# Rotary embedding of the attention block: Q/K row layout, table loads, projections, and tile pools resized to match

A Trainium2 kernel in Tile, reviewed for correctness before it was run.

## The reference

~~~python
import numpy as np
import jax
import jax.numpy as jnp
def _softmax(x, axis=-1):
    return jax.nn.softmax(x, axis=axis)
def _gelu(x):
    return jax.nn.gelu(x, approximate=True)
def _silu(x):
    return jax.nn.silu(x)
def _sigmoid(x):
    return jax.nn.sigmoid(x)
def _layernorm(x, axis=-1, eps=1e-05):
    m = jnp.mean(x, axis=axis, keepdims=True)
    v = jnp.var(x, axis=axis, keepdims=True)
    return (x - m) / jnp.sqrt(v + eps)
def _scatter_add(tgt, idx, src, axis=0):
    return tgt.at[idx].add(src)
def _segment_sum(src, seg, n):
    return jax.ops.segment_sum(src, seg, n)
kernel_name = 'mk_seq_postln_d1_jaxref_r8_a663a2'
def setup_inputs(seed: int=0):
    np.random.seed(seed)
    _w = jnp.asarray
    def _L0_attn_setup():
        import jax, jax.numpy as jnp
        import numpy as np
        BATCH, SEQ, EMBED = (8, 128, 256)
        HEADS, LATENT = (16, 64)
        HEAD_DIM = EMBED // HEADS
        NOPE = HEAD_DIM // 4
        ROPE_D = HEAD_DIM - NOPE
        THETA = 10000.0
        def _rope_tables(seq_len):
            freqs = 1.0 / THETA ** (jnp.arange(0, ROPE_D, 2, dtype=jnp.float32) / ROPE_D)
            emb = jnp.arange(seq_len, dtype=jnp.float32)[:, None] * freqs[None, :]
            return (jnp.cos(emb), jnp.sin(emb))
        def _apply_rope(x, cos, sin):
            xe, xo = (x[..., ::2], x[..., 1::2])
            return jnp.concatenate([xe * cos - xo * sin, xo * cos + xe * sin], axis=-1)
        key = jax.random.key(seed)
        ks = jax.random.split(key, 5)
        x = jax.random.normal(ks[0], (BATCH, SEQ, EMBED), jnp.float32)
        Wq = jax.random.normal(ks[1], (EMBED, EMBED), jnp.float32) * 0.02
        Wkv_down = jax.random.normal(ks[2], (EMBED, LATENT), jnp.float32) * 0.02
        Wk_up = jax.random.normal(ks[3], (LATENT, EMBED), jnp.float32) * 0.02
        Wv_up = jax.random.normal(ks[4], (LATENT, EMBED), jnp.float32) * 0.02
        return {'x': x, 'Wq': Wq, 'Wkv_down': Wkv_down, 'Wk_up': Wk_up, 'Wv_up': Wv_up}
    _L0_attn_in = _L0_attn_setup()
    def _L0_ffn_setup():
        import jax, jax.numpy as jnp
        import numpy as np
        DIM = 256
        INTER = 176
        N_EXPERTS = 16
        TOP_K = 2
        N_SHARED = 2
        SHARED_INTER = N_SHARED * INTER
        def _swiglu(t, wa, wb, wo):
            h = jax.nn.silu(t @ wa.T) * (t @ wb.T)
            return h @ wo.T
        key = jax.random.key(seed)
        ks = jax.random.split(key, 9)
        s = 0.02
        return {'x': jax.random.normal(ks[0], (4, 256, DIM), dtype=jnp.float32), 'gate_w': jax.random.normal(ks[1], (N_EXPERTS, DIM), dtype=jnp.float32) * s, 'w1': jax.random.normal(ks[2], (N_EXPERTS, INTER, DIM), dtype=jnp.float32) * s, 'w2': jax.random.normal(ks[3], (N_EXPERTS, DIM, INTER), dtype=jnp.float32) * s, 'w3': jax.random.normal(ks[4], (N_EXPERTS, INTER, DIM), dtype=jnp.float32) * s, 'sw1': jax.random.normal(ks[5], (SHARED_INTER, DIM), dtype=jnp.float32) * s, 'sw2': jax.random.normal(ks[6], (DIM, SHARED_INTER), dtype=jnp.float32) * s, 'sw3': jax.random.normal(ks[7], (SHARED_INTER, DIM), dtype=jnp.float32) * s}
    _L0_ffn_in = _L0_ffn_setup()
    _d = {'L0_attn_x': _L0_attn_in['x'], 'L0_attn_Wq': _L0_attn_in['Wq'], 'L0_attn_Wkv_down': _L0_attn_in['Wkv_down'], 'L0_attn_Wk_up': _L0_attn_in['Wk_up'], 'L0_attn_Wv_up': _L0_attn_in['Wv_up'], 'L0_ffn_gate_w': _L0_ffn_in['gate_w'], 'L0_ffn_w1': _L0_ffn_in['w1'], 'L0_ffn_w2': _L0_ffn_in['w2'], 'L0_ffn_w3': _L0_ffn_in['w3'], 'L0_ffn_sw1': _L0_ffn_in['sw1'], 'L0_ffn_sw2': _L0_ffn_in['sw2'], 'L0_ffn_sw3': _L0_ffn_in['sw3']}
    _x0 = _d['L0_attn_x']
    _d['L0_attn_x'] = jax.random.normal(jax.random.fold_in(jax.random.key(seed), 1), (1, 2048, 256), dtype=_x0.dtype)
    del _x0
    return _d
def reference(L0_attn_x, L0_attn_Wq, L0_attn_Wkv_down, L0_attn_Wk_up, L0_attn_Wv_up, L0_ffn_gate_w, L0_ffn_w1, L0_ffn_w2, L0_ffn_w3, L0_ffn_sw1, L0_ffn_sw2, L0_ffn_sw3):
    def _L0_attn_ref(x, Wq, Wkv_down, Wk_up, Wv_up):
        import jax, jax.numpy as jnp
        import numpy as np
        BATCH, SEQ, EMBED = (8, 128, 256)
        HEADS, LATENT = (16, 64)
        HEAD_DIM = EMBED // HEADS
        NOPE = HEAD_DIM // 4
        ROPE_D = HEAD_DIM - NOPE
        THETA = 10000.0
        def _rope_tables(seq_len):
            freqs = 1.0 / THETA ** (jnp.arange(0, ROPE_D, 2, dtype=jnp.float32) / ROPE_D)
            emb = jnp.arange(seq_len, dtype=jnp.float32)[:, None] * freqs[None, :]
            return (jnp.cos(emb), jnp.sin(emb))
        def _apply_rope(x, cos, sin):
            xe, xo = (x[..., ::2], x[..., 1::2])
            return jnp.concatenate([xe * cos - xo * sin, xo * cos + xe * sin], axis=-1)
        B, S, E = x.shape
        q = (x @ Wq).reshape(B, S, HEADS, HEAD_DIM).transpose(0, 2, 1, 3)
        q_nope, q_rope = (q[..., :NOPE], q[..., NOPE:])
        c_kv = x @ Wkv_down
        k = (c_kv @ Wk_up).reshape(B, S, HEADS, HEAD_DIM).transpose(0, 2, 1, 3)
        v = (c_kv @ Wv_up).reshape(B, S, HEADS, HEAD_DIM).transpose(0, 2, 1, 3)
        k_nope, k_rope = (k[..., :NOPE], k[..., NOPE:])
        cos, sin = _rope_tables(S)
        q_rope = _apply_rope(q_rope, cos, sin)
        k_rope = _apply_rope(k_rope, cos, sin)
        qf = jnp.concatenate([q_nope, q_rope], axis=-1)
        kf = jnp.concatenate([k_nope, k_rope], axis=-1)
        scale = jnp.float32(1.0 / np.sqrt(HEAD_DIM))
        scores = jnp.einsum('bhqd,bhkd->bhqk', qf, kf) * scale
        causal = jnp.triu(jnp.ones((S, S), dtype=bool), k=1)
        scores = jnp.where(causal, -jnp.inf, scores)
        weights = jax.nn.softmax(scores, axis=-1)
        out = jnp.einsum('bhqk,bhkd->bhqd', weights, v)
        return out.transpose(0, 2, 1, 3).reshape(B, S, E)
    def _L0_ffn_ref(x, gate_w, w1, w2, w3, sw1, sw2, sw3):
        import jax, jax.numpy as jnp
        import numpy as np
        DIM = 256
        INTER = 176
        N_EXPERTS = 16
        TOP_K = 2
        N_SHARED = 2
        SHARED_INTER = N_SHARED * INTER
        def _swiglu(t, wa, wb, wo):
            h = jax.nn.silu(t @ wa.T) * (t @ wb.T)
            return h @ wo.T
        shape = x.shape
        t = x.reshape(-1, DIM)
        scores = jax.nn.softmax(t @ gate_w.T, axis=-1)
        weights, indices = jax.lax.top_k(scores, TOP_K)
        y = jnp.zeros_like(t)
        for e in range(N_EXPERTS):
            w_e = jnp.sum(jnp.where(indices == e, weights, 0.0), axis=-1)
            y = y + _swiglu(t, w1[e], w3[e], w2[e]) * w_e[:, None]
        z = _swiglu(t, sw1, sw3, sw2)
        return (y + z).reshape(shape)
    x = L0_attn_x
    x = _layernorm(x + _L0_attn_ref(x, L0_attn_Wq, L0_attn_Wkv_down, L0_attn_Wk_up, L0_attn_Wv_up), axis=-1)
    x = _layernorm(x + _L0_ffn_ref(x, L0_ffn_gate_w, L0_ffn_w1, L0_ffn_w2, L0_ffn_w3, L0_ffn_sw1, L0_ffn_sw2, L0_ffn_sw3), axis=-1)
    return x
_drawn_inputs = setup_inputs
def setup_inputs(seed=0):
    import zlib
    import numpy as np
    out = dict(_drawn_inputs(seed))
    spreads = {}
    factors = {'L0_attn_Wq': 8.0,
     'L0_attn_Wkv_down': 8.0,
     'L0_attn_Wk_up': 8.0,
     'L0_attn_Wv_up': 8.0,
     'L0_ffn_gate_w': 8.0,
     'L0_ffn_w1': 8.0,
     'L0_ffn_w2': 8.0,
     'L0_ffn_w3': 8.0,
     'L0_ffn_sw1': 2.893,
     'L0_ffn_sw2': 2.868,
     'L0_ffn_sw3': 2.863}
    for name, (base, spread) in spreads.items():
        noise = np.random.default_rng([zlib.crc32(name.encode()), seed]).standard_normal(out[name].shape)
        drawn = base * np.exp(spread * noise) if base else spread * noise
        out[name] = jnp.asarray(drawn.astype(out[name].dtype))
    for name, factor in factors.items():
        out[name] = (out[name] * factor).astype(out[name].dtype)
    return out
~~~

## The kernel before

This version passed the check below.

~~~python
from contextlib import ExitStack
import numpy as np
import concourse.bass as bass
import concourse.tile as tile
from concourse import mybir
from concourse._compat import with_exitstack
from concourse.masks import make_identity
F32 = mybir.dt.float32
AF = mybir.ActivationFunctionType
ALU = mybir.AluOpType
AX = mybir.AxisListType
PSUM = bass.MemoryType.PSUM
P = 128
S, E = 2048, 256
H, HD, LAT = 16, 16, 64
NOPE, RD = 4, 12
G = 4
PAD = 32
ONE = HD
CH = 512
NCH = S // CH
NEXP, INTER, SHARED = 16, 176, 352
NF = NEXP * INTER
FTOT = NF + SHARED
HK = INTER // 2
SCH = [(0, P), (P, P), (2 * P, SHARED - 2 * P)]
NSC = len(SCH)
TT = S // P
NBLK = (2 * S - NEXP) // P + NEXP
SLOTS = NBLK * P
LEAD = 19
SCALE = 0.25
EPS = 1e-5
NEG = -1.0e30
@with_exitstack
def block_kernel(
    ctx: ExitStack,
    tc: tile.TileContext,
    x: bass.AP,
    wq: bass.AP,
    wkd: bass.AP,
    wk: bass.AP,
    wv: bass.AP,
    rope: bass.AP,
    gate: bass.AP,
    w1: bass.AP,
    w3: bass.AP,
    w2: bass.AP,
    out: bass.AP,
):
    nc = tc.nc
    const = ctx.enter_context(tc.tile_pool(name="const", bufs=1))
    ident = const.tile([P, P], F32, tag="ident", name="ident")
    make_identity(nc, ident)
    qmask = const.tile([P, P], F32, tag="qmask", name="qmask")
    nc.gpsimd.memset(qmask, 0.0)
    nc.gpsimd.affine_select(
        out=qmask, in_=qmask, pattern=[[-1, P]], base=0, channel_multiplier=1,
        compare_op=ALU.is_ge, fill=NEG,
    )
    eps = const.tile([P, 1], F32, tag="eps", name="eps")
    nc.gpsimd.memset(eps, EPS)
    gw = const.tile([P, 2, NEXP], F32, tag="gw", name="gw")
    rank = const.tile([P, NEXP], F32, tag="rank", name="rank")
    nc.gpsimd.iota(
        rank, pattern=[[-1, NEXP]], base=NEXP, channel_multiplier=0,
        allow_small_or_imprecise_dtypes=True,
    )
    mv = const.tile([P, S // P, 2], F32, tag="mv", name="mv")
    xr = [const.tile([P, 4, E], F32, tag=f"xr{c}", name=f"xr{c}") for c in range(NCH)]
    w13 = const.tile([P, 2, NEXP, 2 * INTER], F32, tag="w13", name="w13")
    sw1 = const.tile([P, 2, SHARED], F32, tag="sw1", name="sw1")
    sw3 = const.tile([P, 2, SHARED], F32, tag="sw3", name="sw3")
    sw2 = const.tile([P, NSC, E], F32, tag="sw2", name="sw2")
    dram = ctx.enter_context(tc.tile_pool(name="dram", bufs=1, space=bass.MemoryType.DRAM))
    xg = dram.tile([SLOTS, E], F32, tag="xg", name="xg")
    yg = dram.tile([SLOTS, E], F32, tag="yg", name="yg")
    with ExitStack() as att:
        ap1 = att.enter_context(tc.tile_pool(name="ap1", bufs=1))
        kv = att.enter_context(tc.tile_pool(name="kv", bufs=8))
        wk2 = att.enter_context(tc.tile_pool(name="wk2", bufs=2))
        wk3 = att.enter_context(tc.tile_pool(name="wk3", bufs=3))
        wkp = att.enter_context(tc.tile_pool(name="wkp", bufs=9))
        ps_sc = att.enter_context(tc.tile_pool(name="ps_sc", bufs=7, space=PSUM))
        ps_av = att.enter_context(tc.tile_pool(name="ps_av", bufs=1, space=PSUM))
        wqs = ap1.tile([P, 2, 2, G * P], F32, tag="wqs", name="wqs")
        wkds = ap1.tile([P, 2, LAT], F32, tag="wkds", name="wkds")
        wks = ap1.tile([LAT + 1, 2, G * P], F32, tag="wks", name="wks")
        wvs = ap1.tile([LAT + 1, G * P], F32, tag="wvs", name="wvs")
        cs = ap1.tile([P, 2, S], F32, tag="cs", name="cs")
        xT = [ap1.tile([P, 2, CH], F32, tag=f"xT{c}", name=f"xT{c}") for c in range(NCH)]
        ckv = [ap1.tile([LAT + 1, CH], F32, tag=f"ckv{c}", name=f"ckv{c}") for c in range(NCH)]
        def load_x(c):
            nc.sync.dma_start(
                out=xr[c], in_=x[c * CH : (c + 1) * CH, :].rearrange("(t p) e -> p t e", p=P)
            )
        load_x(0)
        nc.sync.dma_start(out=wkds, in_=wkd.rearrange("(k p) l -> p k l", p=P))
        nc.sync.dma_start(out=wqs, in_=wq.rearrange("(k p) a m -> p k a m", p=P))
        nc.sync.dma_start(out=wks, in_=wk)
        nc.sync.dma_start(out=wvs, in_=wv)
        for j in range(4):
            nc.sync.dma_start(out=cs[PAD * j : PAD * (j + 1)], in_=rope)
        for c in range(1, NCH):
            load_x(c)
        nc.sync.dma_start(out=gw, in_=gate.rearrange("(k p) n -> p k n", p=P))
        for j, w in ((0, w1), (1, w3)):
            for k in range(2):
                nc.sync.dma_start(
                    out=w13[:, k, :, j * INTER : (j + 1) * INTER],
                    in_=w[k * P : (k + 1) * P, :NF].rearrange("p (n f) -> p n f", f=INTER),
                )
            nc.sync.dma_start(
                out=(sw1, sw3)[j], in_=w[:, NF:].rearrange("(k p) f -> p k f", p=P)
            )
        for i, (o, m) in enumerate(SCH):
            nc.sync.dma_start(out=sw2[:m, i, :], in_=w2[NF + o : NF + o + m, :])
        zero = ap1.tile([P, E], F32, tag="zero", name="zero")
        nc.gpsimd.memset(zero, 0.0)
        for b in range(NBLK):
            nc.sync.dma_start(out=xg[b * P : (b + 1) * P, :], in_=zero)
        qs, ks, vs, qa, pm, avs = {}, {}, {}, {}, {}, {}
        def pe(op, *args, **kw):
            tc.keep_in_program_order(op(*args, **kw))
        def matmul(*args, **kw):
            pe(nc.tensor.matmul, *args, **kw)
        def transpose(*args):
            pe(nc.tensor.transpose, *args)
        def bank(name):
            return ps_sc.tile([P, CH], F32, tag="sc", name=name)
        def prologue(c):
            for k in range(2):
                pt = bank(f"pt{c}_{k}")
                for t in range(4):
                    transpose(pt[:, t * P : (t + 1) * P], xr[c][:, t, k * P : (k + 1) * P], ident)
                nc.scalar.copy(xT[c][:, k, :], pt)
            nc.gpsimd.memset(ckv[c][LAT : LAT + 1, :], 1.0)
            pc = bank(f"pc{c}")
            for k in range(2):
                matmul(
                    pc[:LAT, :], lhsT=wkds[:, k, :], rhs=xT[c][:, k, :],
                    start=(k == 0), stop=(k == 1),
                )
            nc.scalar.copy(ckv[c][:LAT, :], pc[:LAT, :])
        def rotated(pss, c, pool, tag, name):
            tmp = wk2.tile([P, 2, CH], F32, tag="rot", name=f"rot_{name}")
            for a in range(2):
                nc.vector.tensor_tensor(
                    tmp[:, a, :], pss[a], cs[:, a, c * CH : (c + 1) * CH], ALU.mult
                )
            r = pool.tile([P, CH], F32, tag=tag, name=name)
            nc.gpsimd.tensor_tensor(r, tmp[:, 0, :], tmp[:, 1, :], ALU.add)
            return r
        def project_k(g, c):
            pk = [bank(f"pk{g}_{c}_{a}") for a in range(2)]
            for a in range(2):
                matmul(
                    pk[a], lhsT=wks[:, a, g * P : (g + 1) * P], rhs=ckv[c],
                    start=True, stop=True,
                )
            ks[g, c] = rotated(pk, c, kv, "k", f"k{g}_{c}")
        def project_q(g, c):
            pq = [bank(f"pq{g}_{c}_{a}") for a in range(2)]
            for a in range(2):
                for k in range(2):
                    matmul(
                        pq[a], lhsT=wqs[:, k, a, g * P : (g + 1) * P], rhs=xT[c][:, k, :],
                        start=(k == 0), stop=(k == 1),
                    )
            qs[g, c] = rotated(pq, c, wk3, "q", f"q{g}_{c}")
        def project_v(g, c):
            pv = bank(f"pv{g}_{c}")
            for b in range(4):
                matmul(
                    pv[:, b * P : (b + 1) * P], lhsT=ckv[c][:, b * P : (b + 1) * P],
                    rhs=wvs[:, g * P : (g + 1) * P], start=True, stop=True,
                )
            vs[g, c] = kv.tile([P, CH], F32, tag="v", name=f"v{g}_{c}")
            nc.scalar.copy(vs[g, c], pv)
        class Maxima:
            def __init__(self, g, c, t, kc):
                self.g, self.c, self.t, self.kc = g, c, t, kc
                self.n = CH if kc < c else (t + 1) * P
                if (g, c) not in pm:
                    pm[g, c] = wk3.tile([P, 4, 4, NCH], F32, tag="pm", name=f"pm{g}_{c}")
            def products(self, heads):
                g, c, t, kc, n = self.g, self.c, self.t, self.kc, self.n
                self.ps = {}
                for j in heads:
                    r = PAD * j
                    self.ps[j] = bank(f"m{g}_{c}_{t}_{kc}_{j}")
                    matmul(
                        self.ps[j][:, :n], lhsT=qs[g, c][r : r + PAD, t * P : (t + 1) * P],
                        rhs=ks[g, kc][r : r + PAD, :n], start=True, stop=True,
                    )
            def reductions(self):
                t, kc = self.t, self.kc
                for j, ps in self.ps.items():
                    if kc == self.c:
                        diag = ps[:, t * P : (t + 1) * P]
                        nc.vector.tensor_tensor(diag, diag, qmask, ALU.add)
                    nc.vector.tensor_reduce(
                        pm[self.g, self.c][:, t, j, kc : kc + 1], ps[:, : self.n], AX.X, ALU.max
                    )
        def negated(g, c):
            nm = wk2.tile([P, 4, 4, PAD], F32, tag="nm", name=f"nm{g}_{c}")
            nc.gpsimd.memset(nm, 0.0)
            nc.vector.tensor_reduce(
                nm[:, :, :, ONE], pm[g, c][:, :, :, : c + 1], AX.X, ALU.max, negate=True
            )
            return nm
        def shift(g, c, nm):
            pn = bank(f"pn{g}_{c}")
            for t in range(4):
                transpose(
                    pn[:, t * P : (t + 1) * P], nm[:, t].rearrange("p h d -> p (h d)"), ident
                )
            qa[g, c] = wk3.tile([P, CH], F32, tag="qa", name=f"qa{g}_{c}")
            nc.vector.tensor_tensor(qa[g, c], qs[g, c], pn, ALU.add)
        class Weighted:
            def __init__(self, g, c, kb):
                self.g, self.c, self.kb = g, c, kb
                self.n0 = max(0, kb - 4 * c) * P
                self.pr = {}
            def products(self, heads):
                g, c, kb, n0 = self.g, self.c, self.kb, self.n0
                self.ps = {}
                for j in heads:
                    r = PAD * j
                    self.ps[j] = bank(f"s{g}_{c}_{kb}_{j}")
                    matmul(
                        self.ps[j][:, n0:],
                        lhsT=ks[g, kb // 4][r : r + PAD, (kb % 4) * P : (kb % 4 + 1) * P],
                        rhs=qa[g, c][r : r + PAD, n0:], start=True, stop=True,
                    )
            def exponentials(self):
                g, c, kb, n0 = self.g, self.c, self.kb, self.n0
                for j, ps in self.ps.items():
                    pr = wkp.tile([P, CH], F32, tag="pr", name=f"p{g}_{c}_{kb}_{j}")
                    nc.scalar.activation(pr[:, n0:], ps[:, n0:], AF.Exp, scale=SCALE)
                    if kb >= 4 * c:
                        diag = pr[:, n0 : n0 + P]
                        nc.gpsimd.affine_select(
                            out=diag, in_=diag, pattern=[[1, P]], base=0, channel_multiplier=-1,
                            compare_op=ALU.is_ge, fill=0.0,
                        )
                    self.pr[j] = pr
            def values(self, half):
                g, c, kb, n0 = self.g, self.c, self.kb, self.n0
                mid = (n0 + CH) // 2 if kb and n0 < 2 * P else CH
                a, b = ((n0, mid), (mid, CH))[half]
                last = 4 * c + 3
                if kb == 0 and half == 0:
                    avs[g, c] = ps_av.tile([P, CH], F32, tag="av", name=f"av{g}_{c}")
                if a < b:
                    for j in range(4):
                        r = PAD * j
                        o = (kb % 4) * P + r
                        matmul(
                            avs[g, c][r : r + PAD, a:b], lhsT=vs[g, kb // 4][:, o : o + PAD],
                            rhs=self.pr[j][:, a:b], start=(kb == 0), stop=(kb == last),
                        )
                if kb == last and half == 1:
                    av = wk2.tile([P, CH], F32, tag="avs", name=f"avs{g}_{c}")
                    nc.scalar.copy(av, avs[g, c])
                    avs[g, c] = av
        def finish(g, c):
            po = ps_sc.tile([P, 4, 4, PAD], F32, tag="sc", name=f"po{g}_{c}")
            for t in range(4):
                transpose(
                    po[:, t].rearrange("p h d -> p (h d)"), avs[g, c][:, t * P : (t + 1) * P], ident
                )
            rs = wk2.tile([P, 4, 4, 1], F32, tag="rs", name=f"rs{g}_{c}")
            nc.vector.reciprocal(rs, po[:, :, :, ONE : ONE + 1])
            oh = wk2.tile([P, 4, 4, HD], F32, tag="oh", name=f"oh{g}_{c}")
            nc.vector.tensor_tensor(oh, po[:, :, :, :HD], rs.to_broadcast([P, 4, 4, HD]), ALU.mult)
            xg = xr[c][:, :, g * 4 * HD : (g + 1) * 4 * HD]
            nc.gpsimd.tensor_tensor(xg, xg, oh.rearrange("p t h d -> p t (h d)"), ALU.add)
            if g == G - 1:
                for t in range(4):
                    st = wk2.tile([P, 6], F32, tag="st", name=f"st{c}_{t}")
                    nc.vector.bn_stats(st, xr[c][:, t, :])
                    nc.vector.bn_aggr(mv[:, 4 * c + t, :], st)
        phases = [(g, c) for g in range(G) for c in reversed(range(NCH))]
        ahead = [(g, c, t, kc) for g, c in phases for t in range(4) for kc in range(c + 1)]
        behind = [(g, c, kb) for g, c in phases for kb in range(4 * c + 4)]
        per = len(ahead) // G
        at = {}
        def put(step, what):
            at.setdefault(step, []).append(what)
        for g in range(G):
            o = g * per
            for u, c in ((8, 2), (20, 1), (30, 0)):
                put(o + u, lambda g=g, c=c: project_q(g, c))
            for c, u in enumerate((2, 5, 11, 13)):
                put(o + u, lambda g=g, c=c: project_v(g, c))
            if g + 1 < G:
                for c, u in enumerate((16, 22, 26, 28)):
                    put(o + u, lambda g=g, c=c: project_k(g + 1, c))
                put(o + 33, lambda g=g: project_q(g + 1, NCH - 1))
        for i, (g, c, t, kc) in enumerate(ahead):
            if i + 1 == len(ahead) or ahead[i + 1][:2] != (g, c):
                def late(i=i, g=g, c=c):
                    nm = negated(g, c)
                    put(i + 2, lambda: shift(g, c, nm))
                put(i, late)
        for i, (g, c, kb) in enumerate(behind):
            if kb == 4 * c + 3:
                put(i + LEAD + 3, lambda g=g, c=c: finish(g, c))
        for c in range(NCH):
            prologue(c)
        for c in range(NCH):
            project_k(0, c)
        project_q(0, NCH - 1)
        before = None
        for step in range(len(behind) + LEAD + 4):
            m = Maxima(*ahead[step]) if step < len(ahead) else None
            i = step - LEAD
            s = Weighted(*behind[i]) if 0 <= i < len(behind) else None
            for half in range(2):
                if m:
                    m.products((0, 1) if half == 0 else (2, 3))
                if s:
                    s.products((2, 3) if half == 0 else (0, 1))
                if m:
                    m.reductions()
                if s:
                    s.exponentials()
                if before:
                    before.values(half)
            before = s
            for what in at.pop(step, ()):
                what()
    fp1 = ctx.enter_context(tc.tile_pool(name="fp1", bufs=1))
    fp2 = ctx.enter_context(tc.tile_pool(name="fp2", bufs=2))
    fp3 = ctx.enter_context(tc.tile_pool(name="fp3", bufs=3))
    fp4 = ctx.enter_context(tc.tile_pool(name="fp4", bufs=4))
    ps_a = ctx.enter_context(tc.tile_pool(name="ps_a", bufs=2, space=PSUM))
    w2r = fp1.tile([HK, 2, NEXP, E], F32, tag="w2r", name="w2r")
    for j in range(2):
        nc.sync.dma_start(
            out=w2r[:, j],
            in_=w2[:NF, :].rearrange("(n j q) e -> j q n e", j=2, q=HK)[j],
        )
    before = fp1.tile([P, P], F32, tag="before", name="before")
    nc.gpsimd.memset(before, 1.0)
    nc.gpsimd.affine_select(
        out=before, in_=before, pattern=[[1, P]], base=0, channel_multiplier=-1,
        compare_op=ALU.is_gt, fill=0.0,
    )
    ones = fp1.tile([P, P], F32, tag="ones", name="ones")
    nc.gpsimd.memset(ones, 1.0)
    blocks = fp1.tile([1, NBLK], F32, tag="blocks", name="blocks")
    nc.gpsimd.iota(
        blocks, pattern=[[1, NBLK]], base=0, channel_multiplier=0,
        allow_small_or_imprecise_dtypes=True,
    )
    rstd = fp1.tile([P, TT], F32, tag="rstd", name="rstd")
    nc.scalar.activation(rstd, mv[:, :, 1], AF.Sqrt, bias=eps)
    nc.vector.reciprocal(rstd, rstd)
    x1T = {}
    hot = fp1.tile([P, 2, TT, NEXP], F32, tag="hot", name="hot")
    gates = fp1.tile([P, 2, TT], F32, tag="gates", name="gates")
    both = fp1.tile([P, TT, NEXP], F32, tag="both", name="both")
    def prepare(c):
        for t in range(4):
            i = 4 * c + t
            nc.vector.tensor_scalar(
                xr[c][:, t, :], xr[c][:, t, :], mv[:, i, 0:1], rstd[:, i : i + 1],
                ALU.subtract, ALU.mult,
            )
        x1T[c] = fp1.tile([P, 2, CH], F32, tag=f"x1T{c}", name=f"x1T{c}")
        for k in range(2):
            pt = ps_a.tile([P, CH], F32, tag="h", name=f"pt1_{c}_{k}")
            for t in range(4):
                nc.tensor.transpose(
                    pt[:, t * P : (t + 1) * P], xr[c][:, t, k * P : (k + 1) * P], ident
                )
            nc.scalar.copy(x1T[c][:, k, :], pt)
        lg = ps_a.tile([P, 4, NEXP], F32, tag="y", name=f"lg{c}")
        for t in range(4):
            for k in range(2):
                nc.tensor.matmul(
                    lg[:, t, :], lhsT=x1T[c][:, k, t * P : (t + 1) * P], rhs=gw[:, k, :],
                    start=(k == 0), stop=(k == 1),
                )
        def small(tag, last=NEXP):
            return fp2.tile([P, 4, last], F32, tag=tag, name=f"{tag}_{c}")
        def wide(a):
            return a.to_broadcast([P, 4, NEXP])
        ranks = rank.unsqueeze(1).to_broadcast([P, 4, NEXP])
        top = small("top", 1)
        nc.vector.tensor_reduce(top[:, :, 0], lg, AX.X, ALU.max)
        pr = small("pr")
        nc.vector.tensor_tensor(pr, lg, wide(top), ALU.subtract)
        nc.scalar.activation(pr, pr, AF.Exp)
        tot = small("tot", 1)
        nc.vector.tensor_reduce(tot[:, :, 0], pr, AX.X, ALU.add)
        nc.vector.reciprocal(tot, tot)
        nc.vector.tensor_tensor(pr, pr, wide(tot), ALU.mult)
        tiles = slice(4 * c, 4 * c + 4)
        def first_of_largest(of, j):
            best = gates[:, j, tiles].unsqueeze(2)
            nc.vector.tensor_reduce(best[:, :, 0], of, AX.X, ALU.max)
            hit = small(f"hit{j}")
            nc.vector.tensor_tensor(hit, of, wide(best), ALU.is_equal)
            nc.vector.tensor_tensor(hit, hit, ranks, ALU.mult)
            at = small(f"at{j}", 1)
            nc.vector.tensor_reduce(at[:, :, 0], hit, AX.X, ALU.max)
            nc.vector.tensor_tensor(hot[:, j, tiles, :], ranks, wide(at), ALU.is_equal)
        first_of_largest(pr, 0)
        rest = small("rest")
        nc.vector.scalar_tensor_tensor(
            rest, hot[:, 0, tiles, :], -2.0, pr, ALU.mult, ALU.add
        )
        first_of_largest(rest, 1)
        nc.vector.tensor_tensor(
            both[:, tiles, :], hot[:, 0, tiles, :], hot[:, 1, tiles, :], ALU.add
        )
    def shared(c, z):
        hs = []
        for i, (o, m) in enumerate(SCH):
            pss = []
            for w in (sw1, sw3):
                ph = ps_a.tile([P, CH], F32, tag="h", name=f"h{c}_{i}")
                for k in range(2):
                    nc.tensor.matmul(
                        ph[:m, :], lhsT=w[:, k, o : o + m], rhs=x1T[c][:, k, :],
                        start=(k == 0), stop=(k == 1),
                    )
                pss.append(ph)
            u = fp2.tile([P, CH], F32, tag="u", name=f"u{c}_{i}")
            nc.scalar.activation(u[:m, :], pss[0][:m, :], AF.Silu)
            h = fp4.tile([P, CH], F32, tag="h", name=f"sh{c}_{i}")
            nc.vector.tensor_tensor(h[:m, :], u[:m, :], pss[1][:m, :], ALU.mult)
            hs.append(h)
        for half in range(2):
            pz = ps_a.tile([P, 2, E], F32, tag="y", name=f"pz{c}_{half}")
            for t in range(2):
                o = (2 * half + t) * P
                for i, (_, m) in enumerate(SCH):
                    nc.tensor.matmul(
                        pz[:, t, :], lhsT=hs[i][:m, o : o + P], rhs=sw2[:m, i, :],
                        start=(i == 0), stop=(i == NSC - 1),
                    )
            nc.vector.tensor_tensor(
                z[:, 4 * c + 2 * half : 4 * c + 2 * half + 2, :], pz,
                xr[c][:, 2 * half : 2 * half + 2, :], ALU.add,
            )
    def slots():
        flat = both.rearrange("p t n -> p (t n)")
        pr = ps_a.tile([P, TT, NEXP], F32, tag="h", name="pr_before")
        nc.tensor.matmul(
            pr.rearrange("p t n -> p (t n)"), lhsT=before, rhs=flat, start=True, stop=True
        )
        pt = ps_a.tile([P, TT, NEXP], F32, tag="h", name="pt_all")
        nc.tensor.matmul(
            pt.rearrange("p t n -> p (t n)"), lhsT=ones, rhs=flat, start=True, stop=True
        )
        def running(a, n, name):
            step = 1
            while step < n:
                b = fp1.tile(list(a.shape), F32, tag=f"{name}{step}", name=f"{name}{step}")
                nc.vector.tensor_copy(b[:, :step], a[:, :step])
                nc.vector.tensor_tensor(b[:, step:], a[:, step:], a[:, : n - step], ALU.add)
                a, step = b, 2 * step
            return a
        here = fp1.tile([P, TT, NEXP], F32, tag="here", name="here")
        nc.vector.tensor_copy(here, pt)
        upto = running(here, TT, "upto")
        count = upto[:, TT - 1, :]
        whole = fp1.tile([P, NEXP], mybir.dt.int32, tag="whole", name="whole")
        nc.vector.tensor_scalar(whole, count, float(P - 1), None, ALU.add)
        nc.vector.tensor_scalar(whole, whole, 7, None, ALU.logical_shift_right)
        nb = fp1.tile([P, NEXP], F32, tag="nb", name="nb")
        nc.vector.tensor_copy(nb, whole)
        end = running(nb, NEXP, "end")
        start = fp1.tile([P, NEXP], F32, tag="start", name="start")
        nc.vector.tensor_tensor(start, end, nb, ALU.subtract)
        base = fp1.tile([P, TT, NEXP], F32, tag="base", name="base")
        nc.vector.tensor_tensor(base, upto, here, ALU.subtract)
        nc.vector.tensor_tensor(base, base, pr, ALU.add)
        nc.vector.scalar_tensor_tensor(
            base, start.unsqueeze(1).to_broadcast([P, TT, NEXP]), float(P), base,
            ALU.mult, ALU.add,
        )
        slot = fp1.tile([P, 2, TT], mybir.dt.int32, tag="slot", name="slot")
        for j in range(2):
            of = fp2.tile([P, TT, NEXP], F32, tag="of", name=f"of{j}")
            nc.vector.tensor_tensor(of, base, hot[:, j], ALU.mult)
            fs = fp2.tile([P, TT], F32, tag="fs", name=f"fs{j}")
            nc.vector.tensor_reduce(fs, of, AX.X, ALU.add)
            nc.vector.tensor_copy(slot[:, j], fs)
        past = fp1.tile([1, NBLK, NEXP], F32, tag="past", name="past")
        nc.vector.tensor_tensor(
            past, end[0:1].unsqueeze(1).to_broadcast([1, NBLK, NEXP]),
            blocks.unsqueeze(2).to_broadcast([1, NBLK, NEXP]), ALU.is_le,
        )
        owner = fp1.tile([1, NBLK], F32, tag="owner", name="owner")
        nc.vector.tensor_reduce(owner, past, AX.X, ALU.add)
        own = fp1.tile([1, NBLK], mybir.dt.int32, tag="own", name="own")
        nc.vector.tensor_scalar(own, owner, float(NEXP - 1), None, ALU.min)
        return slot, own
    def dispatch(slot):
        for i in range(TT):
            for j in range(2):
                nc.gpsimd.indirect_dma_start(
                    out=xg[:, :],
                    out_offset=bass.IndirectOffsetOnAxis(ap=slot[:, j, i : i + 1], axis=0),
                    in_=xr[i // 4][:, i % 4, :], in_offset=None,
                )
    def load_block(b):
        xb = fp4.tile([P, E], F32, tag="xb", name=f"xb{b}")
        nc.sync.dma_start(out=xb, in_=xg[b * P : (b + 1) * P, :])
        return xb
    def routed(b, xb, own):
        e = nc.values_load(
            own[0:1, b : b + 1], engines=[mybir.EngineType.PE], min_val=0, max_val=NEXP - 1,
            skip_runtime_bounds_check_because="a count of experts, held below their number",
        )
        px = ps_a.tile([P, 2, P], F32, tag="t", name=f"px{b}")
        for k in range(2):
            nc.tensor.transpose(px[:, k, :], xb[:, k * P : (k + 1) * P], ident)
        xbT = fp3.tile([P, 2, P], F32, tag="xbT", name=f"xbT{b}")
        nc.vector.tensor_copy(xbT, px)
        ph = ps_a.tile([P, 2 * INTER], F32, tag="h", name=f"ph{b}")
        for k in range(2):
            nc.tensor.matmul(
                ph, lhsT=xbT[:, k, :],
                rhs=w13[:, k].rearrange("p n f -> p (n f)")[
                    :, bass.ds(e * (2 * INTER), 2 * INTER)
                ],
                start=(k == 0), stop=(k == 1),
            )
        u = fp2.tile([P, INTER], F32, tag="ru", name=f"ru{b}")
        nc.scalar.activation(u, ph[:, :INTER], AF.Silu)
        h = fp2.tile([P, INTER], F32, tag="rh", name=f"rh{b}")
        nc.vector.tensor_tensor(h, u, ph[:, INTER:], ALU.mult)
        pT = ps_a.tile([P, 2, P], F32, tag="t", name=f"pT{b}")
        for k in range(2):
            nc.tensor.transpose(pT[:HK, k, :], h[:, k * HK : (k + 1) * HK], ident)
        hT = fp3.tile([HK, 2, P], F32, tag="hT", name=f"hT{b}")
        nc.scalar.copy(hT, pT[:HK])
        py = ps_a.tile([P, E], F32, tag="y", name=f"py{b}")
        for k in range(2):
            nc.tensor.matmul(
                py, lhsT=hT[:, k, :],
                rhs=w2r[:, k].rearrange("p n e -> p (n e)")[:, bass.ds(e * E, E)],
                start=(k == 0), stop=(k == 1),
            )
        yb = fp3.tile([P, E], F32, tag="yb", name=f"yb{b}")
        nc.scalar.copy(yb, py)
        nc.sync.dma_start(out=yg[b * P : (b + 1) * P, :], in_=yb)
    def combine(i, z, slot):
        r = z[:, i, :]
        for j in range(2):
            g = fp4.tile([P, E], F32, tag="g", name=f"g{i}_{j}")
            nc.gpsimd.indirect_dma_start(
                out=g, out_offset=None, in_=yg[:, :],
                in_offset=bass.IndirectOffsetOnAxis(ap=slot[:, j, i : i + 1], axis=0),
            )
            nc.vector.scalar_tensor_tensor(
                r, g, gates[:, j, i : i + 1], r, ALU.mult, ALU.add
            )
        st = fp2.tile([P, 6], F32, tag="st2", name=f"st2_{i}")
        nc.vector.bn_stats(st, r)
        m2 = fp2.tile([P, 2], F32, tag="m2", name=f"m2_{i}")
        nc.vector.bn_aggr(m2, st)
        rs = fp2.tile([P, 1], F32, tag="rs2", name=f"rs2_{i}")
        nc.scalar.activation(rs, m2[:, 1:2], AF.Sqrt, bias=eps)
        nc.vector.reciprocal(rs, rs)
        o = fp2.tile([P, E], F32, tag="o", name=f"o{i}")
        nc.vector.tensor_scalar(o, r, m2[:, 0:1], rs, ALU.subtract, ALU.mult)
        nc.sync.dma_start(out=out[i * P : (i + 1) * P, :], in_=o)
    for c in range(NCH):
        prepare(c)
    slot, own = slots()
    dispatch(slot)
    z = fp1.tile([P, TT, E], F32, tag="z", name="z")
    for c in range(2):
        shared(c, z)
    for b in range(NBLK):
        routed(b, load_block(b), own)
    for c in range(2, NCH):
        shared(c, z)
    for i in range(TT):
        combine(i, z, slot)
def _rope_rows():
    freqs = np.float32(1.0) / np.float32(10000.0) ** (
        np.arange(0, RD, 2, dtype=np.float32) / np.float32(RD)
    )
    emb = np.arange(S, dtype=np.float32)[None, :] * freqs[:, None].astype(np.float32)
    half = RD // 2
    t = np.zeros((PAD, 2, S), np.float32)
    t[:NOPE, 0] = 1.0
    t[ONE, 0] = 1.0
    t[NOPE : NOPE + half, 0] = t[NOPE + half : HD, 0] = np.cos(emb)
    t[NOPE : NOPE + half, 1] = -np.sin(emb)
    t[NOPE + half : HD, 1] = np.sin(emb)
    return t
def _rotation_operands(w, ones_row):
    even = list(range(NOPE, HD, 2))
    odd = list(range(NOPE + 1, HD, 2))
    k = w.shape[0]
    heads = w.reshape(k, H, HD)
    o = np.zeros((k + ones_row, 2, H, PAD), w.dtype)
    o[:k, 0, :, :HD] = heads[:, :, list(range(NOPE)) + even + odd]
    o[:k, 1, :, NOPE:HD] = heads[:, :, odd + even]
    if ones_row:
        o[k, 0, :, ONE] = 1.0
    return o.reshape(k + ones_row, 2, H * PAD)
def kernel(**inputs):
    import concourse.bacc as _bacc
    from concourse.bass_utils import run_bass_kernel_spmd as _run
    a = {k.removeprefix("L0_"): np.asarray(v) for k, v in inputs.items()}
    wv = np.zeros((LAT + 1, H, PAD), np.float32)
    wv[:LAT, :, :HD] = a["attn_Wv_up"].reshape(LAT, H, HD)
    wv[LAT, :, ONE] = 1.0
    arrays = {
        "x": a["attn_x"].reshape(S, E),
        "wq": _rotation_operands(a["attn_Wq"], 0),
        "wkd": a["attn_Wkv_down"],
        "wk": _rotation_operands(a["attn_Wk_up"], 1),
        "wv": wv.reshape(LAT + 1, H * PAD),
        "rope": _rope_rows(),
        "gate": a["ffn_gate_w"].T,
        "w1": np.concatenate([a["ffn_w1"].reshape(NF, E), a["ffn_sw1"]]).T,
        "w3": np.concatenate([a["ffn_w3"].reshape(NF, E), a["ffn_sw3"]]).T,
        "w2": np.concatenate([a["ffn_w2"].transpose(0, 2, 1).reshape(NF, E), a["ffn_sw2"].T]),
    }
    arrays = {f"in_{k}_dram": np.ascontiguousarray(v) for k, v in arrays.items()}
    nc = _bacc.Bacc("TRN2", target_bir_lowering=False, num_devices=1)
    args = [
        nc.dram_tensor(k, v.shape, mybir.dt.from_np(v.dtype), kind="ExternalInput").ap()
        for k, v in arrays.items()
    ]
    args.append(nc.dram_tensor("out_0_dram", (S, E), F32, kind="ExternalOutput").ap())
    with tile.TileContext(nc) as tc:
        block_kernel(tc, *args)
    r = _run(nc, [arrays], core_ids=[0])
    return r.results[0]["out_0_dram"].reshape(1, S, E)
~~~

## The change

Each head occupies 32 rows, of which the upper ones were zero. The change uses rows 20 to 31 for the rotary partner terms. Q then needs one projection and one multiply by a combined cos/sin table, while K carries its rotated part twice, and the 32-row dot product adds the cosine and sine terms itself. This removes half of the Q projection matmuls, one Vector multiply and the GpSimd add per Q tile. The SBUF for the new table comes from fewer buffers for `rot`, `nm`, `q` and `v`.

~~~diff
--- before.py
+++ after.py
@@ -15,8 +15,9 @@
 H, HD, LAT = 16, 16, 64
 NOPE, RD = 4, 12
 G = 4
 PAD = 32
+LOW = HD + NOPE
 ONE = HD
 CH = 512
 NCH = S // CH
 NEXP, INTER, SHARED = 16, 176, 352
@@ -77,8 +78,9 @@
     yg = dram.tile([SLOTS, E], F32, tag="yg", name="yg")
     with ExitStack() as att:
         ap1 = att.enter_context(tc.tile_pool(name="ap1", bufs=1))
         kv = att.enter_context(tc.tile_pool(name="kv", bufs=8))
+        wk1 = att.enter_context(tc.tile_pool(name="wk1", bufs=1))
         wk2 = att.enter_context(tc.tile_pool(name="wk2", bufs=2))
         wk3 = att.enter_context(tc.tile_pool(name="wk3", bufs=3))
         wkp = att.enter_context(tc.tile_pool(name="wkp", bufs=9))
         ps_sc = att.enter_context(tc.tile_pool(name="ps_sc", bufs=7, space=PSUM))
@@ -87,8 +89,9 @@
         wkds = ap1.tile([P, 2, LAT], F32, tag="wkds", name="wkds")
         wks = ap1.tile([LAT + 1, 2, G * P], F32, tag="wks", name="wks")
         wvs = ap1.tile([LAT + 1, G * P], F32, tag="wvs", name="wvs")
         cs = ap1.tile([P, 2, S], F32, tag="cs", name="cs")
+        cq = ap1.tile([P, S], F32, tag="cq", name="cq")
         xT = [ap1.tile([P, 2, CH], F32, tag=f"xT{c}", name=f"xT{c}") for c in range(NCH)]
         ckv = [ap1.tile([LAT + 1, CH], F32, tag=f"ckv{c}", name=f"ckv{c}") for c in range(NCH)]
         def load_x(c):
             nc.sync.dma_start(
@@ -99,9 +102,15 @@
         nc.sync.dma_start(out=wqs, in_=wq.rearrange("(k p) a m -> p k a m", p=P))
         nc.sync.dma_start(out=wks, in_=wk)
         nc.sync.dma_start(out=wvs, in_=wv)
         for j in range(4):
-            nc.sync.dma_start(out=cs[PAD * j : PAD * (j + 1)], in_=rope)
+            r = PAD * j
+            nc.sync.dma_start(out=cs[r : r + LOW], in_=rope[:LOW])
+            nc.sync.dma_start(out=cs[r + LOW : r + PAD], in_=rope[NOPE:HD])
+        for j in range(4):
+            r = PAD * j
+            nc.sync.dma_start(out=cq[r : r + LOW], in_=rope[:LOW, 0, :])
+            nc.sync.dma_start(out=cq[r + LOW : r + PAD], in_=rope[NOPE:HD, 1, :])
         for c in range(1, NCH):
             load_x(c)
         nc.sync.dma_start(out=gw, in_=gate.rearrange("(k p) n -> p k n", p=P))
         for j, w in ((0, w1), (1, w3)):
@@ -118,8 +127,14 @@
         zero = ap1.tile([P, E], F32, tag="zero", name="zero")
         nc.gpsimd.memset(zero, 0.0)
         for b in range(NBLK):
             nc.sync.dma_start(out=xg[b * P : (b + 1) * P, :], in_=zero)
+        for k in range(2):
+            w = wqs[:, k].rearrange("p a (h d) -> p a h d", d=PAD)
+            nc.gpsimd.tensor_copy(w[:, 0, :, LOW:], w[:, 1, :, NOPE:HD])
+        for a in range(2):
+            w = wks[:, a].rearrange("p (h d) -> p h d", d=PAD)
+            nc.gpsimd.tensor_copy(w[:, :, LOW:], w[:, :, NOPE:HD])
         qs, ks, vs, qa, pm, avs = {}, {}, {}, {}, {}, {}
         def pe(op, *args, **kw):
             tc.keep_in_program_order(op(*args, **kw))
         def matmul(*args, **kw):
@@ -141,42 +156,37 @@
                     pc[:LAT, :], lhsT=wkds[:, k, :], rhs=xT[c][:, k, :],
                     start=(k == 0), stop=(k == 1),
                 )
             nc.scalar.copy(ckv[c][:LAT, :], pc[:LAT, :])
-        def rotated(pss, c, pool, tag, name):
-            tmp = wk2.tile([P, 2, CH], F32, tag="rot", name=f"rot_{name}")
+        def project_k(g, c):
+            tmp = wk1.tile([P, 2, CH], F32, tag="rot", name=f"rot{g}_{c}")
             for a in range(2):
+                pk = bank(f"pk{g}_{c}_{a}")
+                matmul(
+                    pk, lhsT=wks[:, a, g * P : (g + 1) * P], rhs=ckv[c], start=True, stop=True
+                )
                 nc.vector.tensor_tensor(
-                    tmp[:, a, :], pss[a], cs[:, a, c * CH : (c + 1) * CH], ALU.mult
-                )
-            r = pool.tile([P, CH], F32, tag=tag, name=name)
-            nc.gpsimd.tensor_tensor(r, tmp[:, 0, :], tmp[:, 1, :], ALU.add)
-            return r
-        def project_k(g, c):
-            pk = [bank(f"pk{g}_{c}_{a}") for a in range(2)]
-            for a in range(2):
+                    tmp[:, a, :], pk, cs[:, a, c * CH : (c + 1) * CH], ALU.mult
+                )
+            ks[g, c] = kv.tile([P, CH], F32, tag="k", name=f"k{g}_{c}")
+            nc.gpsimd.tensor_tensor(ks[g, c], tmp[:, 0, :], tmp[:, 1, :], ALU.add)
+        def project_q(g, c):
+            pq = bank(f"pq{g}_{c}")
+            for k in range(2):
                 matmul(
-                    pk[a], lhsT=wks[:, a, g * P : (g + 1) * P], rhs=ckv[c],
-                    start=True, stop=True,
-                )
-            ks[g, c] = rotated(pk, c, kv, "k", f"k{g}_{c}")
-        def project_q(g, c):
-            pq = [bank(f"pq{g}_{c}_{a}") for a in range(2)]
-            for a in range(2):
-                for k in range(2):
-                    matmul(
-                        pq[a], lhsT=wqs[:, k, a, g * P : (g + 1) * P], rhs=xT[c][:, k, :],
-                        start=(k == 0), stop=(k == 1),
-                    )
-            qs[g, c] = rotated(pq, c, wk3, "q", f"q{g}_{c}")
+                    pq, lhsT=wqs[:, k, 0, g * P : (g + 1) * P], rhs=xT[c][:, k, :],
+                    start=(k == 0), stop=(k == 1),
+                )
+            qs[g, c] = wk2.tile([P, CH], F32, tag="q", name=f"q{g}_{c}")
+            nc.vector.tensor_tensor(qs[g, c], pq, cq[:, c * CH : (c + 1) * CH], ALU.mult)
         def project_v(g, c):
             pv = bank(f"pv{g}_{c}")
             for b in range(4):
                 matmul(
                     pv[:, b * P : (b + 1) * P], lhsT=ckv[c][:, b * P : (b + 1) * P],
                     rhs=wvs[:, g * P : (g + 1) * P], start=True, stop=True,
                 )
-            vs[g, c] = kv.tile([P, CH], F32, tag="v", name=f"v{g}_{c}")
+            vs[g, c] = kv.tile([P, CH], F32, tag="v", bufs=6, name=f"v{g}_{c}")
             nc.scalar.copy(vs[g, c], pv)
         class Maxima:
             def __init__(self, g, c, t, kc):
                 self.g, self.c, self.t, self.kc = g, c, t, kc
@@ -202,9 +212,9 @@
                     nc.vector.tensor_reduce(
                         pm[self.g, self.c][:, t, j, kc : kc + 1], ps[:, : self.n], AX.X, ALU.max
                     )
         def negated(g, c):
-            nm = wk2.tile([P, 4, 4, PAD], F32, tag="nm", name=f"nm{g}_{c}")
+            nm = wk1.tile([P, 4, 4, PAD], F32, tag="nm", name=f"nm{g}_{c}")
             nc.gpsimd.memset(nm, 0.0)
             nc.vector.tensor_reduce(
                 nm[:, :, :, ONE], pm[g, c][:, :, :, : c + 1], AX.X, ALU.max, negate=True
             )
~~~

## The check

The check is the build for the chip, then a run in the instruction-level simulator with its race detector on. The run must end, and the outputs must be finite and agree with the reference within bounds. The ways it can end:

A. it passes
B. a data race: two accesses to the same memory (SBUF, PSUM or DRAM) that nothing orders, a PSUM bank conflict among them
C. a semaphore race: a wait that different increments can meet, or an increment or clear that is not ordered with a wait and can change what the wait sees
D. deadlock or hang: instructions wait on each other for ever, whether the build finds the cycle, the simulator stops, or the run times out
E. NaN or inf turns up in an output or on the way
F. wrong values: finite, but they differ from the reference by more than the check allows
G. a read of memory that was never written or still holds another tile's data, or an access out of bounds
H. the build refuses the kernel: no space, an operand or instruction that the hardware rules do not allow, or a check of the builder such as low-precision accumulation
I. the chip stops the program with an error

## The review, before the run

**Algebra of the layout.** `LOW` = 20, so `LOW:` and `NOPE:HD` are both 12 wide.
- Q rows 4–15 hold `orig*cos`. Rows 20–31 hold `swapped*(∓sin)`, because `w[:, 0, :, LOW:]` receives `w[:, 1, :, NOPE:HD]` and `cq` receives `rope[NOPE:HD, 1, :]`.
- K rows 20–31 equal K rows 4–15. Both planes of `wks` copy `NOPE:HD` into `LOW:`, and `cs` repeats `rope[NOPE:HD]`.
- The dot product is therefore nope + Σ(q·cos + q'·sin)·k, which is the reference score.
- Row 16 is intact: K gets 1 there, Q gets 0, and `shift` adds −max. Rows 17–19 are zero in weights and tables.

**Uninitialised reads.** Each 32-row band of `cs` and `cq` is written as 20 + 12 rows, so all 128 partitions are covered. The copies into `wqs` and `wks` follow their DMAs in the trace and precede every projection, so Tile sees the dependencies.

**SBUF space.** Per partition, the constants take about 71,520 B.
- The attention pools took about 139,712 B before, a total of 211,232 B.
- Now `cq` adds 8192. `v` saves 4096, `rot` 4096, `nm` 2048 and `q` 2048, a net saving of 4096 B and a total of about 207,136 B.
- The Trainium skill's SBUF page gives about 208 KiB usable (212,992 B), so this fits. Even if `v` kept 8 slots it would equal the old footprint.

**`v` with 6 slots** (o = 40g). The writes for group g+1 come at o+42, 45, 51 and 53. The last reads for group g are `v3` at o+35, `v2` at o+47, `v1` at o+55 and `v0` at o+59. At o+53 the live tiles are `v0`, `v1` and four new ones, exactly 6.

**`nm` with 1 slot.** It lives from `negated` at step e to `shift` at e+2. The pairs are o+15/17, 27/29, 35/37 and 39/41, with no overlap.

**`rot` with 1 slot.** The tile is freed by the GpSimd add, which waits only on a `k` slot. No more than 8 `k` tiles are live. In the prologue the four K projections serialise. The Vector multiplies free the banks, and nothing on that path waits for later PE work.

**`q` with 2 slots: the place deserving least trust.**
- Writes are q3 at o−7, q2 at o+8, q1 at o+20, q0 at o+30 and the next group's q3 at o+33.
- Last reads (`shift`) are at o+17, o+29, o+37 and o+41 for q3, q2, q1 and q0.
- The first three reuses are clean. The next q3 at o+33 finds q1 live until o+37 and q0 until o+41.
- Its Vector multiply must wait, and its `pq` bank stays occupied meanwhile.
- For a deadlock, `shift(g, 1)` would have to depend on that multiply. PE is held in program order, but steps o+34 to o+37 use only q1, q0 and older `qa`. The new q3 is first read at o+40.
- Of the 7 `sc` banks, 6 remain. A half-step takes 4, and `finish` and `shift` take one each, all freed by Vector or Scalar.
- Slots come from a free pool, and other ready Vector work may pass the blocked multiply. The cost is a stall, not a cycle. A strict ring over the 7 banks would deadlock here.

**PSUM and operand rules.** Each projection tile is one 2 KiB bank with `start` on its first matmul. The Q multiply has one PSUM input. GpSimd touches only SBUF. The `wqs` copy is [128,16,12] on both sides and the `wks` copy is [65,16,12] on both sides.

**Races.** All new accesses go through Tile tiles. The copies read and write disjoint columns of the same partitions.

**Numerics.** Q's cosine and sine parts are summed inside the fp32 matmul instead of beforehand. That is a rounding-level change, while the smallest routing gaps are expected to be far larger.

**API.** `bufs=6` on `kv.tile` and `nc.gpsimd.tensor_copy` are call forms not already present in the old kernel.

Chances: A 0.88, B 0.01, C 0.005, D 0.04, E 0.01, F 0.02, G 0.01, H 0.02, I 0.005.

Forecast: A

## The result

The version passed the check. It also gave the right result on a Trainium2 chip.

## Which parts matter

Each of these was run through the same check:

- the change without its part at lines 145 to 170 (from `def rotated(pss, c, pool, tag, name):`) of the kernel before: was refused by the build ("ValueError: Not enough space for pool "wkp" with 18 kb per partition, max_allocated=0 in MemoryType.SB. There was 17.5625 kb per partition left /   Pool allocated at kernel.py:85 /   line 654, in kernel: block_kernel(tc, *args)")

## Why

The version passed the check and gave the right result on a Trainium2 chip. Five places carried the risk.

**Space.** One run decides this. With the part from `def rotated(...)` to the end of `project_q` left out, `rot` keeps two buffers and `q` three, while `cq` (8192 B) still arrives. `v` at six slots and `nm` at one give back 6144 B of that.

By count this comes to 213,280 B per partition, of which 194,848 B lie before `wkp`. The builder reported 17.5625 kb left (17,984 B) for the 18 kb pool, so by this count the limit is 212,832 B, and the variant is 448 B over. The full change needs 207,136 B and leaves 5,696 B. The run removes the `rot` and `q` savings together. By the same count either saving alone would have fitted (not run).

**Values.** The partner rows work only if weights, tables and both operands agree.
- For Q, `nc.gpsimd.tensor_copy(w[:, 0, :, LOW:], w[:, 1, :, NOPE:HD])` puts the swapped columns in rows 20 to 31. `cq` multiplies them by `rope[NOPE:HD, 1, :]`.
- For K, both planes are copied and `cs` repeats `rope[NOPE:HD]`, so rows 20 to 31 equal rotated rows 4 to 15.

The 32-row product is then the old score. Copying only plane 0 of `wks` would leave those K rows without their sine term. Partner rows starting at row 16 would write over the `ONE` row that carries the shift by the maximum (changing `LOW` alone to 16 would also set 16 columns against 12 in the copies). Neither was run.

**Order of the weight copies.** They follow the loads of `wqs` and `wks` in the trace and precede every projection. Tile tracks both dependencies. The strips read and written are disjoint columns of the same partitions.

**`q` with two slots.** Let o be the first step of a group. Writes come at o−7, o+8, o+20 and o+30, then o+33 for the next group. The last reads, in `shift`, come at o+17, o+29, o+37 and o+41.

Only the write at o+33 meets two live tiles, q1 and q0. The waiter is the multiply of `project_q(g+1, NCH - 1)` at o+33. The holder's release, the add in `shift(g, 1)`, comes later in code, at o+37. The new tile is first read at o+40, so no PE instruction before the release needs it. Its `pq` bank stays held, which leaves six of the seven `sc` banks for the work in between.

One slot would have closed a cycle. `Maxima` for chunk 2 at o+16 needs q2, q2 needs q3's slot, and q3 is released by `shift` at o+17, whose transposes follow on a PE held in program order (not run).

**`v`, `nm` and `rot`.** `v` peaks at exactly six live tiles at o+53: `v0`, `v1` and four new ones. `nm` is written at o+15, 27, 35 and 39 and read for the last time two steps later, so one slot never overlaps. `rot` is released by the GpSimd add, which waits only for a `k` slot. At most eight `k` tiles are live.

**Not settled.** No run isolates the slot counts, the layout or the copies. Nothing printed shows whether the multiply at o+33 really stalls, or for how long.

## On a chip

The chip run gave the right result, so nothing is open for this version on that run. The Trainium skill's "GPSIMD Engine Reference" describes stale reads on silicon when a Pool instruction reads partitions that a different core wrote in the preceding one. Here the code avoids the case, since the new GpSimd copies read and write the same partitions.

## The review in hindsight

The forecast was right. The deciding step was the `q` count: it found the one write, at o+33, that meets two live tiles, and then checked that "steps o+34 to o+37 use only q1, q0 and older `qa`. The new q3 is first read at o+40." That turned a suspicious wait into a stall.

The space sum also held. Adding 2048 B to its total of 211,232 B before gives the count for the refused variant, 213,280 B, and its 207,136 B after fitted; the builder printed only what was left, so no message checks the totals to the byte. The limit used, 212,992 B, was 160 B above the one the builder's message implies with that count, which made no difference here.

One link rested on the model rather than on a line of the kernel: "other ready Vector work may pass the blocked multiply". The pass agrees with it but does not show the schedule.

## What to carry to other kernels

When a change adds a resident table and pays for it with fewer buffers, total the bytes per partition for the whole set of edits; here one subset of them missed the limit by 448 B. For each tag that loses a slot, list the step of every first write and last read. Where a write meets a full set, check that nothing in program order before the release needs the waiting tile, that the waiting instruction cannot hold up the releasing one in an engine's queue, and that what it holds meanwhile, here a PSUM bank, leaves enough for the work in between. When an operand layout gains rows, follow them through the weights, the tables and both sides of the product.
